# A change to a kernel

A Trainium2 kernel in raw Bass. Each change is traced through the code before it is run; then its result is given, and at the end why.

## The inputs

From the reference program:

~~~python
kernel_name = 'mk_gnn_ffn_d4_gnn_r16_923d71'
~~~

The reference program's inputs, by name, type and shape:

~~~text
x: float32 [625, 512]
src: int32 [10000]
dst: int32 [10000]
edge_attr_128: float32 [10000, 128]
node_vec1: float32 [625, 1]
L0_gnn_eps: float32 []
L0_gnn_W1: float32 [512, 1024]
L0_gnn_b1: float32 [1024]
L0_gnn_g1: float32 [1024]
L0_gnn_be1: float32 [1024]
L0_gnn_W2: float32 [1024, 512]
L0_gnn_b2: float32 [512]
L0_gnn_g2: float32 [512]
L0_gnn_be2: float32 [512]
L0_ffn_router_w: float32 [512, 8]
L0_ffn_w1: float32 [8, 512, 128]
L0_ffn_b1: float32 [8, 128]
L0_ffn_w2: float32 [8, 128, 512]
L0_ffn_b2: float32 [8, 512]
L0_ffn_gamma: float32 [8, 512]
L0_ffn_beta: float32 [8, 512]
L1_gnn_We: float32 [3, 128, 512]
L1_gnn_be: float32 [3, 512]
L1_gnn_eps: float32 [3]
L1_gnn_W1: float32 [3, 512, 512]
L1_gnn_b1: float32 [3, 512]
L1_gnn_W2: float32 [3, 512, 512]
L1_gnn_b2: float32 [3, 512]
L1_gnn_gamma: float32 [3, 512]
L1_gnn_beta: float32 [3, 512]
L1_gnn_Wf: float32 [512, 512]
L1_gnn_bf: float32 [512]
L1_ffn_w_gating: float32 [512, 6]
L1_ffn_gamma: float32 [512]
L1_ffn_w1: float32 [6, 512, 128]
L1_ffn_w2: float32 [6, 128, 512]
L2_gnn_f_w1: float32 [64, 16]
L2_gnn_f_b1: float32 [16]
L2_gnn_f_w2: float32 [16, 16]
L2_gnn_f_b2: float32 [16]
L2_gnn_s1_w: float32 [4, 16, 512]
L2_gnn_s1_b: float32 [4, 512]
L2_gnn_b1_w: float32 [4, 16, 512]
L2_gnn_b1_b: float32 [4, 512]
L2_gnn_wq: float32 [4, 512, 512]
L2_gnn_bq: float32 [4, 512]
L2_gnn_wk: float32 [4, 512, 512]
L2_gnn_bk: float32 [4, 512]
L2_gnn_wv: float32 [4, 512, 512]
L2_gnn_bv: float32 [4, 512]
L2_gnn_wo: float32 [4, 512, 512]
L2_gnn_bo: float32 [4, 512]
L2_gnn_s2_w: float32 [4, 16, 512]
L2_gnn_s2_b: float32 [4, 512]
L2_gnn_b2_w: float32 [4, 16, 512]
L2_gnn_b2_b: float32 [4, 512]
L2_gnn_m_w1: float32 [4, 512, 512]
L2_gnn_m_b1: float32 [4, 512]
L2_gnn_m_w2: float32 [4, 512, 512]
L2_gnn_m_b2: float32 [4, 512]
L2_ffn_router_w: float32 [64, 512]
L2_ffn_bias_corr: float32 [64]
L2_ffn_Wg: float32 [64, 512, 160]
L2_ffn_Wu: float32 [64, 512, 160]
L2_ffn_Wd: float32 [64, 160, 512]
L2_ffn_sWg: float32 [512, 512]
L2_ffn_sWu: float32 [512, 512]
L2_ffn_sWd: float32 [512, 512]
L3_gnn_W1: float32 [512, 512]
L3_gnn_b1: float32 [512]
L3_gnn_W2: float32 [512, 512]
L3_gnn_b2: float32 [512]
L3_ffn_gate_w: float32 [512, 8]
L3_ffn_gate_b: float32 [8]
L3_ffn_w1: float32 [8, 512, 1024]
L3_ffn_b1: float32 [8, 1024]
L3_ffn_w2: float32 [8, 1024, 512]
L3_ffn_b2: float32 [8, 512]
~~~

## The kernel

This version passes the check below. Parts that the changes do not touch are left out, as marked.

~~~python
import concourse.bass as bass
from concourse import mybir
from contextlib import ExitStack
F32 = mybir.dt.float32
BF16 = mybir.dt.bfloat16
I32 = mybir.dt.int32
U32 = mybir.dt.uint32
ALU = mybir.AluOpType
ACT = mybir.ActivationFunctionType
AX = mybir.AxisListType
N, E, D = 625, 10000, 512
R = 125
T = N // R
PARTS = ((0, 112), (112, R))
EC = E // R
HF = 313
# ... lines 17 to 22 stand in the diff
class Chain:
    def __init__(self, engine, sem):
        self.engine, self.sem, self.n = engine, sem, 0
    def mark(self, ins):
# ... lines 27 to 30 left out
    def link(self, ins):
        self.mark(ins)
        self.wait()
# ... lines 34 to 106 left out
def clear_retired(sp, retired):
    for _, by_name in retired:
        for x in by_name.values():
# ... lines 110 to 123 left out
def gather_attributes(nc, pool, p, b, A, slots):
    for t in slots:
        if t >= GATHER_RING:
            pool.wait_ge(p.attr_in[t % GATHER_RING], 16 * (t // GATHER_RING))
        nc.gpsimd.indirect_dma_start(raw_slot(b, t), None, A["edge_attr_128"],
                                     bass.IndirectOffsetOnAxis(ap=b.slot_edge[:, t:t + 1], axis=0))\
            .then_inc(p.attr_in[t % GATHER_RING], 16)
def edges_block(nc, p, b, A):
# ... lines 132 to 138 left out
    G, NG, NB = 10, EC // 10, T
    KR, RG, RR, LG = 6, 4, 3, 4
# ... lines 141 to 159 left out
    with nc.Block(no_gpsimd_drain=True) as block:
# ... lines 161 to 176 left out
        def _(pool):
            nc.gpsimd.iota(b.iota_int[:, :], pattern=[[1, 640]], base=0, channel_multiplier=0).then_inc(s["iota_set"], 1)
            nc.gpsimd.iota(b.eid_int[:, :], pattern=[[1, EC]], base=0, channel_multiplier=EC).then_inc(s["iota_set"], 1)
# ... lines 180 to 182 left out
            nc.gpsimd.affine_select(out=b.tri[:, :], in_=b.tri[:, :], compare_op=ALU.is_gt, fill=0.0,
                                    base=0, pattern=[[1, 128]], channel_multiplier=-1).then_inc(s["constants"], 1)
# ... lines 185 to 187 left out
            nc.gpsimd.affine_select(out=b.ident[:, :], in_=b.ident[:, :], compare_op=ALU.not_equal, fill=1.0,
                                    base=0, pattern=[[-1, 128]], channel_multiplier=1).then_inc(s["pool_done"], 1)
# ... lines 190 to 202 left out
        def _(pe):
# ... lines 204 to 224 left out
            for t in range(NSLOT):
                if t % LG == 0:
                    pe.load(bases[t // LG % 2], b.slot_off[0:1, t:t + LG])
                off = pe.snap(bases[t // LG % 2][t % LG], min_val=0, max_val=(T - 1) * D)
                half = pe.snap(off >> 1, min_val=0, max_val=(T - 1) * D // 2)
                pe.wait_ge(s["key_hot"], t + 1)
                pe.wait_ge(s["row_hot"], t // RG + 1)
                row = row_hot[t // RG % RR][:, t % RG, :]
                nc.tensor.matmul(near_tiles[:, bass.ds(half, 256)], row, key_hot[t % KR][:, 0:256], start=False,
                                 stop=False, skip_group_check=True)
                nc.tensor.matmul(far_tiles[:, bass.ds(off, 384)], row, key_hot[t % KR][:, 256:640], start=False,
# ... lines 236 to 241 left out
        def _(dve):
# ... lines 243 to 251 left out
            for k in range(NB):
                c.mark(v.tensor_scalar(ge[:, k, :], dst, float(R * k), None, ALU.is_ge))
# ... lines 254 to 258 left out
            c.mark(v.tensor_copy(b.iota[:, :], b.iota_int[:, :]))
# ... lines 260 to 263 left out
            c.link(v.tensor_scalar(src_tile, src, float(R), None, ALU.is_ge))
            for k in range(1, NB):
                c.mark(v.scalar_tensor_tensor(dst_in, ge[:, k, :], -float(R), dst_in, ALU.mult, ALU.add))
                if k > 1:
                    c.mark(v.scalar_tensor_tensor(src_tile, src, float(R * k), src_tile, ALU.is_ge, ALU.add))
                c.wait()
            c.mark(v.scalar_tensor_tensor(src_in, src_tile, -float(R), src, ALU.mult, ALU.add))
# ... lines 271 to 305 left out
            c.mark(v.tensor_scalar(place_int[:, 1, :], place_int[:, 0, :], 127, None, ALU.bitwise_and))
# ... lines 307 to 309 left out
            for g in range(NG):
# ... lines 311 to 315 left out
                c.mark(v.tensor_tensor(slot_hot, b.iota[0:R, 0:NSLOT].unsqueeze(1).to_broadcast(wide),
                                       t_of[:, j0:j1].unsqueeze(2).to_broadcast(wide), ALU.is_equal))
                c.link(v.tensor_tensor(place_hot, b.iota[0:R, 0:128].unsqueeze(1).to_broadcast([R, G, 128]),
                                       q_of[:, j0:j1].unsqueeze(2).to_broadcast([R, G, 128]), ALU.is_equal))
# ... lines 320 to 324 left out
            for k in range(NB):
                c.link(v.scalar_tensor_tensor(b.slot_tile[0:R, :], b.iota[0:R, 0:NSLOT], b.few[0:R, 3, k:k + 1],
                                              b.slot_tile[0:R, :], ALU.is_ge, ALU.add))
            c.link(v.tensor_scalar(b.slot_tile[0:R, :], b.slot_tile[0:R, :], float(NB - 1), float(D),
# ... lines 329 to 347 left out
            c.link(v.tensor_scalar(i2, i0, 1023, None, ALU.bitwise_and))
# ... lines 349 to 358 left out
            c.link(v.scalar_tensor_tensor(f1, f0, float(R), f1, ALU.mult, ALU.add))
            c.mark(v.tensor_copy(b.slot_src[:, :], f1))
            for t in range(NSLOT):
                if t >= KR:
                    dve.wait_ge(s["count_mm"], t - KR + 1)
                v.tensor_scalar(key_hot[t % KR], b.iota[:, :], b.slot_key[:, t:t + 1], None, ALU.is_equal)\
# ... lines 365 to 377 left out
        def _(act):
# ... lines 379 to 382 left out
            def distances(g):
                if g >= 2:
                    act.wait_ge(s["row_hot"], g - 1)
                for a in range(RG):
                    nc.scalar.activation(near[g % 2][:, a, :], b.iota[:, 0:R], ACT.Abs,
# ... lines 388 to 403 left out
def l0_gnn_block(nc, p, b, A):
# ... lines 405 to 407 left out
    H1, H2 = 2 * D // 128, D // 128
# ... lines 409 to 562 left out
def l0_ffn_block(nc, p, b, A):
# ... lines 564 to 576 left out
    with nc.Block(no_gpsimd_drain=True) as block:
        @block.sync
        def _(sp):
            sp.dma_start(half[0], A["L0_ffn_gamma"][0:2048].partition_broadcast(128)).then_inc(p.f0_gamma, 16)
            clear_retired(sp, retired)
            sp.wait_ge(s["added"], TD * NE)
# ... lines 583 to 586 left out
        def _(dve):
# ... lines 588 to 596 left out
            def wait_added(e, t):
                if t < TD:
                    dve.wait_ge(s["added"], TD * e + t + 1)
# ... lines 600 to 629 left out
            def accumulate(e):
                for t in range(TD):
                    dve.wait_ge(s["scaled"], e * T + t + 1)
                    if e:
                        dve.wait_ge(s["added"], TD * (e - 1) + t + 1)
                    if e == NE - 1:
                        dve.wait_ge(s["beta_added"], t + 1)
                    v.tensor_tensor(b.X[0:R, t, :], b.X[0:R, t, :], S[e % 3][:, t, :], ALU.add)\
                        .then_inc(s["added"], 1)
# ... lines 639 to 743 left out
def l1_gnn_block(nc, p, b, A, hb):
# ... lines 745 to 756 left out
    NL, GR, HR, PR, G = 3, 12, 8, 3, 4
# ... lines 758 to 796 left out
    with nc.Block(no_gpsimd_drain=True) as block:
        @block.sync
        def _(sp):
            def row(i, name_at, of):
# ... lines 801 to 859 left out
        def _(pool):
            nc.gpsimd.tensor_copy(b.GT[0:32, :], b.ident[0:32, 16:17].to_broadcast([32, NP])).then_inc(s["ones"], 1)
            for layer in range(NL):
                pool.wait_ge(s["hb_stored"], 16 * T * (layer + 1))
                for t in range(NSLOT):
                    if t >= GR:
                        pool.wait_ge(s["sum_mm"], NSLOT * layer + t - GR + 1)
                    nc.gpsimd.indirect_dma_start(
                        edges[t % GR], None, hb,
                        bass.IndirectOffsetOnAxis(ap=b.slot_src[:, t:t + 1], axis=0)).then_inc(arrived[t % GR], 16)
# ... lines 870 to 882 left out
        def _(pe):
# ... lines 884 to 891 left out
            def first(layer, m, bank, group, half):
# ... lines 893 to 921 left out
            def embed(w, rhs, done):
                matmul_columns(nc, b.slot(1), 16, lambda k: w, lambda k: rhs, 1).then_inc(s[done], 1)
# ... lines 924 to 946 left out
            def expert_row(x, t):
# ... lines 948 to 951 left out
                else:
                    pe.wait_ge(s["added"], j - 3)
# ... lines 954 to 1182 left out
        def _(dve):
# ... lines 1184 to 1278 left out
            def expert_added(x, t):
                j = T * x + t
                dve.wait_ge(s["y_mm"], j + 1)
                if x:
                    dve.wait_ge(s["added"], j - T + 1)
                v.scalar_tensor_tensor(b.X[0:R, t, :], b.ps[0:R, 4 + j % 4, :], b.gates[0:R, t, x:x + 1], b.X[0:R, t, :],
                                       ALU.mult, ALU.add).then_inc(s["added"], 1)
# ... lines 1286 to 1315 left out
            for layer in range(NL):
                for t in range(NSLOT):
# ... lines 1318 to 1320 left out
                    v.tensor_scalar(hot[t % HR], b.iota[:, 0:R], b.slot_dst[:, t:t + 1], None, ALU.is_equal)\
# ... lines 1322 to 1355 left out
            for x in range(NE):
                for t in range(T):
                    expert_added(x, t)
                    if x == NE - 1:
                        dve.wait_ge(s["added"], T * x + t + 1)
# ... lines 1361 to 1381 left out
def l2_gnn_block(nc, p, b, A):
# ... lines 1383 to 1390 left out
    P = [b.P[0:R, u, :] for u in range(5)]
# ... lines 1392 to 1407 left out
    with nc.Block(no_gpsimd_drain=True) as block:
        @block.sync
        def _(sp):
# ... lines 1411 to 1414 left out
            for layer in range(NL - 1):
                sb, rows = A["L2_gnn_sb"][layer + 1], A["L2_gnn_rows"][layer + 1]
# ... lines 1417 to 1419 left out
                sp.dma_start(b.RB[:, 0:512], rows[0:512].partition_broadcast(128)).then_inc(p.g2_rows[0], 16)
                sp.wait_ge(s["bo_added"], T * (layer + 1))
                sp.dma_start(b.RB[:, 512:1024], rows[512:1024].partition_broadcast(128)).then_inc(p.g2_rows[1], 16)
# ... lines 1423 to 1429 left out
                sp.dma_start(b.RB[:, 1024:1536], rows[1024:1536].partition_broadcast(128)).then_inc(p.g2_rows[2], 16)
# ... lines 1431 to 1439 left out
        def _(pool):
            def add_row(layer, n, t):
                pool.wait_ge(s["y_ready"], norm(layer, n, t))
                at, done = (512, s["bo_added"]) if n == 0 else (1024, s["mb2_added"])
                ins = nc.gpsimd.tensor_tensor(b.H[0:R, t, :], b.H[0:R, t, :], b.RB[0:R, at:at + D], ALU.add)
# ... lines 1445 to 1448 left out
                ins.then_inc(done, 1)
# ... lines 1450 to 1455 left out
        def _(pe):
# ... lines 1457 to 1462 left out
            def cond(layer, n, t):
# ... lines 1464 to 1467 left out
                for a in range(2):
                    last = nc.tensor.matmul(b.ps[0:R, 6 + a, :], b.GT[:, t * R:(t + 1) * R],
                                            b.affine[n][:, a * D:(a + 1) * D], start=True, stop=True)
# ... lines 1471 to 1478 left out
            def columns(q, i, m, w, group, done):
                acquire(q, i)
                lo, hi = group
                matmul_rows(nc, b.ps[:, i % 4, 0:hi - lo], lambda k: w[:, k, m * 128:(m + 1) * 128],
                            lambda k: b.XT[:, k, lo:hi], KD).then_inc(done, 1)
# ... lines 1484 to 1625 left out
        def _(act):
            def plus_one(layer, n):
                act.wait_ge(p.g2_affine[n], 16 * (layer + 1))
                nc.scalar.activation(b.affine[n][0:32, 0:D], b.affine[n][0:32, 0:D], ACT.Identity,
# ... lines 1630 to 1719 left out
        def _(dve):
# ... lines 1721 to 1756 left out
            def value_out(layer, t):
# ... lines 1758 to 1760 left out
                v.tensor_tensor(b.V[0:R, t, :], b.ps[0:R, 5 - t % 2, :], b.RB[0:R, 0:D], ALU.add).then_inc(s["v_out"], 1)
# ... lines 1762 to 1824 left out
    close_retired(retired)
def l2_experts_block(nc, p, b, A, r):
    retired = retire(p)
    NE, NG, TG, K, NS = r.ne, 8, 4, r.k, r.ns
# ... lines 1829 to 1835 stand in the diff
    units = [(m, lo, hi) for m in range(KD) for lo, hi in ((0, 3 * R), (3 * R, N))]
    pf, lf = (x[:, :, :].rearrange("p t n -> p (t n)") for x in (b.P, b.LOGC))
    ht, vf = (x[:, :, :].rearrange("p t n -> p (t n)") for x in (b.HT, b.V))
    TE = T * NE
# ... lines 1840 to 1843 left out
    picks = table(0, K * TE)
    scores, biased, masked = (by_tile(table(1920 + TE * i)) for i in range(3))
    found, found_int = table(2880, T * K), table(2912, T * K).bitcast(I32)
    in_slot_int, slot_int = (table(2944 + 32 * i, T * K).bitcast(I32) for i in range(2))
    in_slot, slot = (table(3008 + 32 * i, T * K) for i in range(2))
    group_pick = table(2880, TG * T * NG).rearrange("p (k t g) -> p k t g", k=TG, t=T)
    hot = b.RB[0:R, 512:512 + TE]
# ... lines 1851 to 1858 stand in the diff
    place_hot = [lf[0:R, 1408 + 128 * i:1536 + 128 * i] for i in range(RING)]
    slot_value = [lf[0:R, 2176 + 96 * i:2176 + 96 * i + NS] for i in range(RING)]
    row_float = lf[:, 2752:2752 + NS]
    tops, idx, idxf = b.top_val, b.top_idx, b.top_idxf
    DOWN = (0, 1, 2, 3, 5)
    with nc.Block(no_gpsimd_drain=True) as block:
        @block.sync
        def _(sp):
            clear_retired(sp, retired)
            sp.wait_ge(p.f2_stored, 32 * T)
            sp.wait_ge(s["expert"], 1)
            for sl in range(r.early):
                r.load_weights(sp, sl)
# ... lines 1872 to 1883 stand in the diff
                    .then_inc(s["hidden"], 1)
# ... lines 1885 to 1890 stand in the diff
        def _(pe):
            def unit(j):
                m, lo, hi = units[j]
                if j >= 2:
                    pe.wait_ge(s["read"], 2 * (j - 1))
                for i, done in ((0, s["gate_mm"]), (1, s["up_mm"])):
                    matmul_rows(nc, b.ps[:, 2 * (j % 2) + i, 0:hi - lo], lambda k: sW[i][:, k, m * 128:(m + 1) * 128],
                                lambda k: b.XT[:, k, lo:hi], KD).then_inc(done, 1)
            def down(t):
                pe.wait_ge(s["hidden"], 7 if t < 2 else 8)
                matmul_rows(nc, b.ps[0:R, DOWN[t], :], lambda k: b.HT[:, k, t * R:(t + 1) * R],
                            lambda k: sW[2][:, k, :], KD).then_inc(s["down_mm"], 1)
# ... lines 1903 to 1925 left out
            pe.wait_ge(s["first"], 1)
# ... lines 1927 to 1933 left out
            for j in range(T * K):
                pe.wait_ge(s["place_hot"], 2 * (j + 1))
                nc.tensor.matmul(b.ps[:, 7, 0:NS], place_hot[j % RING], slot_value[j % RING],
                                 start=(j == 0), stop=(j == T * K - 1)).then_inc(s["table_mm"], 1)
# ... lines 1938 to 1940 left out
        def _(act):
            act.wait_ge(s["logits"], 1)
            nc.scalar.activation(scores, by_tile(b.ps[0:R, 7, 0:TE]), ACT.Sigmoid).then_inc(s["scores"], 1)
            for j, (m, lo, hi) in enumerate(units):
# ... lines 1945 to 1952 left out
        def _(dve):
# ... lines 1954 to 1967 left out
            def over_places(x):
                return x.unsqueeze(1).to_broadcast([R, K, TE])
            def by_place(x):
                return x.rearrange("p (k a) -> p k a", k=K)
# ... lines 1972 to 1975 left out
            for k in range(TG):
                c.mark(v.tensor_tensor(group_pick[:, k, :, :], b.iota[0:R, 0:NG].unsqueeze(1).to_broadcast([R, T, NG]),
                                       idxf[0:R, :, k:k + 1].to_broadcast([R, T, NG]), ALU.is_equal))
# ... lines 1979 to 1992 left out
            for k in range(K):
                c.mark(v.tensor_tensor(by_tile(picks[:, k * TE:(k + 1) * TE]),
                                       b.iota[0:R, 0:NE].unsqueeze(1).to_broadcast(wide),
                                       idxf[0:R, :, k:k + 1].to_broadcast(wide), ALU.is_equal))
            c.wait()
            v.reduce_sum(hot, picks.rearrange("p (k a) -> p a k", k=K), AX.X).then_inc(s["hot"], 1)
# ... lines 1999 to 2001 left out
            c.link(v.reduce_sum(b.few[0:R, 0, 0:T], r.gates.rearrange("p (k t) -> p t k", k=K), AX.X))
            c.link(v.tensor_scalar(b.few[0:R, 0, 0:T], b.few[0:R, 0, 0:T], 1e-20, None, ALU.add))
            c.link(v.reciprocal(b.few[0:R, 1, 0:T], b.few[0:R, 0, 0:T]))
            c.link(v.tensor_tensor(by_place(r.gates), by_place(r.gates),
                                   b.few[0:R, 1, 0:T].unsqueeze(1).to_broadcast([R, K, T]), ALU.mult))
# ... lines 2007 to 2013 left out
            c.link(v.tensor_copy(first, b.ps[0:NE, 4, 2:3]))
            v.tensor_scalar(diag, b.ident[0:NE, 0:NE], first, 128.0, ALU.mult, ALU.mult).then_inc(s["first"], 1)
            c.link(v.tensor_tensor(ends, first, slots, ALU.add))
            v.tensor_scalar(behind, b.iota[0:NE, 0:NS], ends, None, ALU.is_ge).then_inc(s["behind"], 1)
# ... lines 2018 to 2021 left out
            c.mark(v.tensor_scalar(in_slot_int, found_int, 127, None, ALU.bitwise_and))
            c.link(v.tensor_scalar(slot_int, found_int, 7, None, ALU.arith_shift_right))
            c.mark(v.tensor_copy(in_slot, in_slot_int))
            c.link(v.tensor_copy(slot, slot_int))
# ... lines 2026 to 2032 stand in the diff
                v.tensor_scalar(place_hot[j % RING], b.iota[0:R, 0:128], in_slot[:, j:j + 1], None, ALU.is_equal)\
                    .then_inc(s["place_hot"], 1)
# ... lines 2035 to 2045 stand in the diff
    close_retired(retired)
class Route:
    def __init__(self, nc, b, A, ne, k, ns, rows):
        self.nc, self.b, self.A = nc, b, A
        self.ne, self.k, self.ns, self.rows = ne, k, ns, rows
    def expert(self, sp, sl):
        return sp.value_load(self.b.slot_expert[0:1, sl:sl + 1], min_val=0, max_val=self.ne - 1)
    def weights(self, name, e):
        return self.A[name][bass.ds(e, 1), :, :].rearrange("a p n -> p (a n)")
    def gather(self, pool, sl):
        self.nc.gpsimd.indirect_dma_start(
# ... lines 2057 to 2062 stand in the diff
        super().__init__(nc, b, A, *args)
        at = [2304 * ((u + 3) % self.WR) for u in range(self.WR)]
        self.w_gu = [b.W[:, x:x + self.GU] for x in at]
        self.w_down = [b.W[0:self.HC, x + self.GU:x + 2304] for x in at]
        self.in_rows = [*b.gathered, *(b.V[:, t, :] for t in range(4))]
# ... lines 2068 to 2073 left out
class WideExpertSlots(Route):
    GR, early = 4, 2
    def __init__(self, nc, b, A, *args):
# ... lines 2077 to 2080 left out
        self.in_rows = b.gathered
# ... lines 2082 to 2090 left out
def l2_routed_blocks(nc, p, b, A, r):
    retired = retire(p)
    HE, HC = 160, 80
    NS, WR, GR, YR = r.ns, r.WR, r.GR, 4
# ... lines 2095 to 2097 left out
    w_in, arrived, rows = r.w_in, r.arrived, r.in_rows
    scattered = r.scattered = p.sems(*(f"f2_rows_out{u}" for u in range(YR)))
# ... lines 2100 to 2107 left out
    with nc.Block(no_gpsimd_drain=True) as block:
# ... lines 2109 to 2117 left out
                if sl >= WR:
                    sp.wait_ge(s["y_mm"], sl - WR + 1)
                r.load_weights(sp, sl)
        @block.gpsimd
# ... lines 2122 to 2130 stand in the diff
                    pool.wait_ge(s["x_mm"], sl + 1)
                    r.gather(pool, sl + GR)
        @block.tensor
        def _(pe):
            def rows_transposed(sl):
# ... lines 2136 to 2138 left out
                for k in range(KD):
                    last = nc.tensor.transpose(b.ps[:, sl % 2, k * 128:(k + 1) * 128],
                                               rows[sl % GR][:, k * 128:(k + 1) * 128], b.ident[:, :])
# ... lines 2142 to 2190 left out
        def _(dve):
            v = nc.vector
            for sl in range(NS + 2):
# ... lines 2194 to 2206 left out
                if 0 <= sl - 2 < NS:
                    q = sl - 2
                    dve.wait_ge(s["y_mm"], q + 1)
                    if q >= YR:
                        dve.wait_ge(scattered[q % YR], 16 * (q // YR))
                    v.tensor_scalar(b.result[q % YR][:, :], b.ps[:, 6 + q % 2, :], 1.0, None, ALU.mult).then_inc(s["copied"], 1)
    close_retired(retired)
def l3_block(nc, p, b, A, r2, r3):
    retired = retire(p)
    NE, K, NS, K2 = r3.ne, r3.k, r3.ns, r2.k
    TE = T * NE
    s = semaphores(p, "g3", "chain", "in0", "in1", "in2", "in3", "in4", "summed", "var", "std", "xn_ready", "t_mm", "xt_ready",
                   "deg_mm", "deg_read", "row_summed", "biased", "agg_mm", "agg_ready", "first_mm", "first_read", "second_mm",
                   "var2", "std2", "yn_ready", "t2_mm", "yt_ready", "logits", "hot", "shifted", "exp", "counted", "slots",
                   "base_mm", "base", "behind", "placed", "expert_mm", "expert", "gates_ready", "gates_mm", "gates_out",
                   "place_hot", "table_mm", "node", "row", "b2_mm", "b2_added", "numbered", "values", "b2_zero")
# ... lines 2223 to 2228 left out
    rows = [b.W[0:R, 3072 * t:3072 * (t + 1)].rearrange("p (k d) -> p k d", k=K2) for t in range(T)]
    back = r2.rows[1024:1024 * (K2 + 1), :].rearrange("(k n) d -> n k d", k=K2)
    gate_b, B2 = b.RB[:, 1856:1864], b.RB[:, 1024:1536]
    lf = b.LOGC[:, :, :].rearrange("p t n -> p (t n)")
    def by_tile(x):
        return x.rearrange("p (t e) -> p t e", t=T)
# ... lines 2235 to 2242 stand in the diff
    place_hot = [lf[0:R, 1408 + 128 * i:1536 + 128 * i] for i in range(T * K)]
    slot_value = [lf[0:R, 2688 + 18 * i:2688 + 18 * i + NS] for i in range(T * K)]
    row_float = lf[:, 1312:1312 + NS]
    picks, prod = lf[0:R, 2880:2880 + K * TE], lf[0:R, 2960:2960 + K * TE]
    found, in_slot, slot = (lf[0:R, 3040 + 12 * i:3040 + 12 * i + T * K] for i in range(3))
    found_int, in_slot_int, slot_int = (lf[0:R, 3076 + 12 * i:3076 + 12 * i + T * K].bitcast(I32) for i in range(3))
    hot = lf[0:R, 1340:1340 + TE]
# ... lines 2250 to 2252 left out
    with nc.Block(no_gpsimd_drain=True) as block:
        @block.sync
        def _(sp):
            for u in range(len(r2.scattered)):
                sp.wait_ge(r2.scattered[u], 16 * len(range(u, r2.ns, len(r2.scattered))))
            for t in range(T):
                for lo, hi in PARTS:
                    sp.dma_start(rows[t][lo:hi], back[t * R + lo:t * R + hi, :, :]).then_inc(tile_in[t], 16)
# ... lines 2261 to 2270 left out
                r3.load_first(sp, sl)
                r3.load_second(sp, sl)
            sp.wait_ge(p.f3_stored, 32 * T)
            sp.wait_ge(s["row"], 1)
# ... lines 2275 to 2286 stand in the diff
            for t in range(T):
                pool.wait_ge(s["xn_ready"], t + 1)
                nc.gpsimd.tensor_tensor(b.X[0:R, t, :], b.X[0:R, t, :], b.RB[0:R, 0:D], ALU.add).then_inc(s["biased"], 1)
            pool.wait_ge(p.f3_stored, 32 * T)
            pool.wait_ge(s["node"], 1)
# ... lines 2292 to 2294 left out
        def _(pe):
# ... lines 2296 to 2374 left out
            pe.wait_ge(s["base"], 1)
# ... lines 2376 to 2385 left out
            for j in range(T * K):
                pe.wait_ge(s["place_hot"], 2 * (j + 1))
                nc.tensor.matmul(b.ps[:, 1, 0:NS], place_hot[j], slot_value[j], start=(j == 0), stop=(j == T * K - 1))\
# ... lines 2389 to 2395 left out
        def _(act):
# ... lines 2397 to 2399 left out
            def columns_out(done, ready, t):
                act.wait_ge(s[done], t + 1)
# ... lines 2402 to 2407 left out
            for m, slot in enumerate((0, 1, 3, 2)):
# ... lines 2409 to 2421 left out
        def _(dve):
            c = Chain(dve, s["chain"])
            v = nc.vector
            def variance(t, done):
                c.link(v.bn_stats(b.stats[0:R, t, :], b.X[0:R, t, :]))
                v.bn_aggr(b.mv[0:R, t, :], b.stats[0:R, t, :]).then_inc(s[done], 1)
# ... lines 2428 to 2433 left out
            def gathered_back(t):
                dve.wait_ge(tile_in[t], 32)
                for k in range(K2):
                    if k:
                        dve.wait_ge(s["summed"], K2 * t + k)
                    v.scalar_tensor_tensor(b.X[0:R, t, :], rows[t][:, k, :], r2.gates[:, k * T + t:k * T + t + 1],
# ... lines 2440 to 2474 left out
            for k in range(K):
                c.mark(v.tensor_tensor(by_tile(picks[:, k * TE:(k + 1) * TE]),
                                       b.iota[0:R, 0:NE].unsqueeze(1).to_broadcast([R, T, NE]),
                                       idxf[0:R, :, k:k + 1].to_broadcast([R, T, NE]), ALU.is_equal))
# ... lines 2479 to 2491 left out
            c.link(v.tensor_copy(base, b.ps[0:NE, 5, 2:3]))
            v.tensor_scalar(diag, b.ident[0:NE, 0:NE], base, 128.0, ALU.mult, ALU.mult).then_inc(s["base"], 1)
            c.link(v.tensor_tensor(ends, base, slots, ALU.add))
            v.tensor_scalar(behind, b.iota[0:NE, 0:NS], ends, None, ALU.is_ge).then_inc(s["behind"], 1)
            c.link(v.tensor_tensor(r3.gates[:, T:2 * T], r3.gates[:, 0:T], b.few[0:R, 1, 0:T], ALU.mult))
            dve.wait_ge(s["placed"], 1)
            c.link(v.tensor_tensor(by_place(prod), by_place(picks), b.ps[0:R, 0, 0:TE].unsqueeze(1).to_broadcast([R, K, TE]),
# ... lines 2499 to 2501 left out
            c.mark(v.tensor_scalar(in_slot_int, found_int, 127, None, ALU.bitwise_and))
            c.link(v.tensor_scalar(slot_int, found_int, 7, None, ALU.arith_shift_right))
            c.mark(v.tensor_copy(in_slot, in_slot_int))
            c.link(v.tensor_copy(slot, slot_int))
# ... lines 2506 to 2512 stand in the diff
            v.tensor_tensor(gates.rearrange("p t e -> p (t e)"), prod[:, 0:TE], prod[:, TE:2 * TE], ALU.add)\
                .then_inc(s["gates_ready"], 1)
            for j in range(T * K):
                v.tensor_scalar(place_hot[j], b.iota[0:R, 0:128], in_slot[:, j:j + 1], None, ALU.is_equal)\
                    .then_inc(s["place_hot"], 1)
# ... lines 2518 to 2528 stand in the diff
    close_retired(retired)
def l3_routed_block(nc, p, b, A, r):
    NS, U, GR, YR, H2 = r.ns, 2, r.GR, 4, 2 * D // 128
    s = semaphores(p, "f3x", "x_mm", "xt_ready", "hidden_mm", "hidden_ready", "y_mm", "copied")
    w1_in, w2_in, arrived = r.w1_in, r.w2_in, r.arrived
    scattered = r.scattered = p.sems(*(f"f3_rows_out{u}" for u in range(YR)))
# ... lines 2535 to 2539 left out
    with nc.Block(no_gpsimd_drain=True) as block:
# ... lines 2541 to 2544 left out
                r.load_first(sp, sl)
                sp.wait_ge(s["y_mm"], sl - U + 1)
                r.load_second(sp, sl)
        @block.gpsimd
# ... lines 2549 to 2557 stand in the diff
        @block.tensor
        def _(pe):
            def rows_transposed(sl):
                pe.wait_ge(arrived[sl % GR], 16 * (sl // GR + 1))
                if sl:
                    pe.wait_ge(s["xt_ready"], sl)
                for k in range(KD):
                    last = nc.tensor.transpose(b.ps[:, 0, k * 128:(k + 1) * 128],
                                               r.in_rows[sl % GR][:, k * 128:(k + 1) * 128], b.ident[:, :])
# ... lines 2567 to 2597 left out
        def _(dve):
# ... lines 2599 to 2606 left out
            for sl in range(NS):
# ... lines 2608 to 2610 left out
                if sl >= YR:
                    dve.wait_ge(scattered[sl % YR], 16 * (sl // YR))
                v.tensor_scalar(b.result[sl % YR][:, :], b.ps[:, 6 + sl % U, :], 1.0, None, ALU.mult)\
                    .then_inc(s["copied"], 1)
def output_block(nc, p, b, r, out):
# ... lines 2616 to 2618 left out
    rows = [b.V[0:R, t, :] for t in range(T)], [b.H[0:R, t, :] for t in range(T)]
    with nc.Block(no_gpsimd_drain=True) as block:
        @block.sync
        def _(sp):
            for u in range(len(r.scattered)):
                sp.wait_ge(r.scattered[u], 16 * len(range(u, r.ns, len(r.scattered))))
            for t in range(T):
                for k in range(r.k):
                    at = 1024 * (k + 1) + t * R
                    for lo, hi in PARTS:
                        sp.dma_start(rows[k][t][lo:hi], r.rows[at + lo:at + hi, :]).then_inc(tile_in[t], 16)
            for t in range(T):
                sp.wait_ge(s["summed"], r.k * (t + 1))
                for lo, hi in PARTS:
                    sp.dma_start(out[lo:hi, t * D:(t + 1) * D], b.X[lo:hi, t, :]).then_inc(stored, 16)
            sp.wait_ge(stored, 32 * T)
        @block.vector
        def _(dve):
            for t in range(T):
                dve.wait_ge(tile_in[t], 32 * r.k)
                for k in range(r.k):
                    if k:
                        dve.wait_ge(s["summed"], r.k * t + k)
                    nc.vector.scalar_tensor_tensor(b.X[0:R, t, :], rows[k][t], r.gates[:, k * T + t:k * T + t + 1],
# ... lines 2643 to 2645 left out
def build(nc, A, out, hb, route2, route3):
    ctx = ExitStack()
    with ctx:
# ... lines 2649 to 2651 left out
        b.ps = ctx.enter_context(nc.psum_tensor("ps", [128, 8, 512], F32))
        b.slot = lambda j: b.ps[:, 2 * j:2 * j + 2, :]
        b.X = sb("X", [128, T, D])
        b.XN = sb("XN", [128, T, D])
        b.H = sb("H", [128, T, D])
        b.V = sb("V", [128, T, D])
# ... lines 2658 to 2668 left out
        b.iota = sb("iota", [128, 640])
        b.iota_int = b.V[:, 0:2, :].rearrange("p a n -> p (a n)")[:, 0:640].bitcast(I32)
        b.idx_int = b.V[:, 2, 0:2 * EC].bitcast(I32).rearrange("p (a n) -> p a n", a=2)
        b.eid_int = b.V[:, 3, 0:EC].bitcast(I32)
# ... lines 2673 to 2696 left out
        b.few, b.few_int = sb("few", [128, 5, T]), sb("few_int", [128, 2, T], I32)
        b.row_has = sb("row_has", [128, T])
        b.smax, b.nmax, b.den = sb("smax", [128, 20]), sb("nmax", [128, 20]), sb("den", [128, 20])
        b.scatter_idx = [sb(f"scatter_idx{u}", [128, 1], I32) for u in range(SLOT_UNROLL)]
        b.gather_idx = [sb(f"gather_idx{u}", [128, 1], I32) for u in range(SLOT_UNROLL)]
# ... lines 2702 to 2704 left out
        pf, lf = (x[:, :, :].rearrange("p t n -> p (t n)") for x in (b.P, b.LOGC))
        b.hot = [pf[:, 128 * u:128 * u + R] for u in range(SLOT_UNROLL)]
        b.attr = [pf[:, 512 + 128 * u:640 + 128 * u] for u in range(SLOT_UNROLL)]
        b.eid = lf[:, 128:128 + EC]
        b.slot_src, b.slot_edge, b.slot_off = (lf[:, 512 + 128 * i:512 + 128 * i + NSLOT].bitcast(I32) for i in range(3))
        b.slot_dst = lf[:, 896:896 + NSLOT]
        b.idx = lf[:, 1024:1024 + 2 * EC].rearrange("p (a j) -> p a j", a=2)
        b.result = b.message
        b.slot_node, b.slot_row, b.slot_expert = (lf[:, 128 * i:128 * i + 92].bitcast(I32) for i in range(3))
        b.slot_weight = lf[:, 384:384 + 92]
# ... lines 2715 to 2726 left out
        b.place = take(3 * EC).bitcast(I32).rearrange("p (a j) -> p a j", a=3)
        b.slot_tile = take(NSLOT)
        b.slot_int = take(4 * NSLOT).bitcast(I32).rearrange("p (a j) -> p a j", a=4)
# ... lines 2730 to 2743 left out
def _layout(inputs):
# ... lines 2745 to 2747 left out
    def rows(x):
# ... lines 2749 to 2759 left out
    out = {
        "x": a["x"].reshape(T, R, D).transpose(1, 0, 2).reshape(R, T * D),
        "src": a["src"].reshape(R, EC), "dst": a["dst"].reshape(R, EC),
        "edge_attr_128": a["edge_attr_128"], "node_vec1": a["node_vec1"].reshape(-1),
        "cols": np.concatenate(cols, axis=1),
        "L0_gnn_eps": a["L0_gnn_eps"].reshape(1), "L0_gnn_W1": rows(a["L0_gnn_W1"]), "L0_gnn_W2": rows(a["L0_gnn_W2"]),
        "L0_ffn_router_w": rows(a["L0_ffn_router_w"]), "L0_ffn_beta": a["L0_ffn_beta"],
        "L0_ffn_b2": a["L0_ffn_b2"], "L0_ffn_gamma": a["L0_ffn_gamma"].reshape(-1),
        "L0_ffn_w1": np.concatenate([rows(w) for w in a["L0_ffn_w1"]], axis=1),
        "L0_ffn_w2": np.concatenate(list(a["L0_ffn_w2"]), axis=1),
        "L1_gnn_rows": np.concatenate([a["L1_gnn_be"], a["L1_gnn_b2"], a["L1_gnn_gamma"], a["L1_gnn_beta"]], axis=1),
        "L1_gnn_eps": a["L1_gnn_eps"], "L1_gnn_We": a["L1_gnn_We"],
        "L1_gnn_W12": np.stack([np.concatenate([rows(a["L1_gnn_W1"][i]), rows(a["L1_gnn_W2"][i])], axis=1)
                                for i in range(3)]),
        "L1_gnn_b1": np.stack([col(x) for x in a["L1_gnn_b1"]]),
        "L1_gnn_Wf": rows(a["L1_gnn_Wf"]), "L1_gnn_bf": a["L1_gnn_bf"],
        "L1_ffn_w_gating": rows(a["L1_ffn_w_gating"]), "L1_ffn_gamma": a["L1_ffn_gamma"],
        "L1_ffn_w1": np.concatenate([rows(w) for w in a["L1_ffn_w1"]], axis=1),
        "L1_ffn_w2": np.concatenate(list(a["L1_ffn_w2"]), axis=1),
        "L2_gnn_f_w1": a["L2_gnn_f_w1"], "L2_gnn_f_w2": a["L2_gnn_f_w2"],
        "L2_gnn_sb": np.concatenate([np.concatenate([a[f"L2_gnn_{n}_w"], a[f"L2_gnn_{n}_b"][:, None, :]], axis=1)
                                     for n in ("s1", "b1", "s2", "b2")], axis=2),
        "L2_gnn_Wqkv": np.stack([np.concatenate([rows(a[f"L2_gnn_w{n}"][i]) for n in "qkv"], axis=1)
                                 for i in range(4)]),
        "L2_gnn_cols": np.stack([np.concatenate([col(a[f"L2_gnn_{n}"][i]) for n in ("bq", "bk", "m_b1")], axis=1)
                                 for i in range(4)]),
        "L2_gnn_rows": np.concatenate([a["L2_gnn_bv"], a["L2_gnn_bo"], a["L2_gnn_m_b2"]], axis=1),
        "L2_gnn_wo": np.stack([rows(w) for w in a["L2_gnn_wo"]]),
        "L2_gnn_Wm": np.stack([np.concatenate([rows(a["L2_gnn_m_w1"][i]), rows(a["L2_gnn_m_w2"][i])], axis=1)
                               for i in range(4)]),
        "L2_ffn_router_w": rows(a["L2_ffn_router_w"].T), "L2_ffn_bias_corr": a["L2_ffn_bias_corr"],
        "L2_ffn_sW": np.concatenate([rows(a[f"L2_ffn_{n}"]) for n in ("sWg", "sWu", "sWd")], axis=1),
        "L3_gnn_W12": np.concatenate([rows(a["L3_gnn_W1"].T), rows(a["L3_gnn_W2"].T)], axis=1),
        "L3_gnn_b12": np.concatenate([a["L3_gnn_b1"], a["L3_gnn_b2"]]),
        "L3_ffn_gate_w": rows(a["L3_ffn_gate_w"]), "L3_ffn_gate_b": a["L3_ffn_gate_b"], "L3_ffn_b2": a["L3_ffn_b2"],
        "L3_ffn_w1": np.stack([rows(w) for w in a["L3_ffn_w1"]]),
        "L3_ffn_w2": np.stack([rows(w) for w in a["L3_ffn_w2"]]),
        "L2_ffn_Wgu": np.stack([rows(np.concatenate([a["L2_ffn_Wg"][e], a["L2_ffn_Wu"][e]], axis=1))
                                for e in range(64)]),
        "L2_ffn_Wd": a["L2_ffn_Wd"].reshape(64, 2, 80, D).transpose(0, 2, 1, 3).reshape(64, 80, 2 * D),
# ... lines 2800 to 2802 left out
def kernel(**inputs):
# ... lines 2804 to 2806 left out
    nc = bacc.Bacc("TRN2", target_bir_lowering=False, num_devices=1)
    arrays = {f"in_{k}": v for k, v in _layout(inputs).items()}
    A = {k[3:]: nc.dram_tensor(k, v.shape, mybir.dt.from_np(v.dtype), kind="ExternalInput").ap()
         for k, v in arrays.items()}
# ... lines 2811 to 2819 stand in the diff
    got = np.asarray(r.results[0]["out"])
    return got.reshape(R, T, D).transpose(1, 0, 2).reshape(N, D)
~~~

## The check

Each version is built for the chip and then run in the instruction-level simulator with its race detector on. The run must end, and the outputs must be finite and agree with the reference within bounds. A version can fail by a data race, a semaphore race, a deadlock, NaN or inf, wrong values, a read of memory that it has not written, or a refusal by the build. The simulator fills memory that was never written with NaN and refuses most reads of bytes that still belong to an earlier tile.

## Change 1, to the kernel above

~~~diff
--- before.py
+++ after.py
@@ -17,6 +17,7 @@
 NP = 2 * HF
 KD = D // 128
 NSLOT = 84
+NOWHERE = 16384
 SLOT_UNROLL = 4
 TINY, HUGE = 1e-30, 1e30
 TWO_PI = 6.283185307179586
@@ -1829,7 +1830,7 @@
     RING = 6
     s = semaphores(p, "f2", "chain", "logits", "scores", "gate_mm", "up_mm", "silu", "read", "hidden", "hot", "counted",
                    "slots", "first_mm", "first", "behind", "placed", "expert_mm", "expert", "place_hot", "table_mm", "node",
-                   "row", "down_mm", "added", "numbered", "values")
+                   "row", "down_mm", "added", "numbered", "values", "cleared")
     r.w_in = p.sems(*(f"f2_w_in{u}" for u in range(r.WR)))
     r.arrived = p.sems(*(f"f2_rows_in{u}" for u in range(r.GR)))
     sW = [b.W[:, 2048 * i:2048 * (i + 1)].rearrange("p (k n) -> p k n", k=KD) for i in range(3)]
@@ -1851,8 +1852,6 @@
     prod = ht[0:R, 2560:2560 + K * TE]
     up = [vf[:, 384 * i:384 * (i + 1)] for i in range(2)]
     value, value_int = lf[0:R, 512:512 + T * K], lf[0:R, 544:544 + T * K].bitcast(I32)
-    dump_int, dump, empty, entry_int = (lf[:, 640 + 128 * i:640 + 128 * i + NS] for i in range(4))
-    dump_int, entry_int = dump_int.bitcast(I32), entry_int.bitcast(I32)
     slots, slots_int, slots_sh = lf[0:NE, 1152:1153], lf[0:NE, 1154:1155].bitcast(I32), lf[0:NE, 1156:1157].bitcast(I32)
     first, ends = lf[0:NE, 1158:1159], lf[0:NE, 1160:1161]
     diag, behind = lf[0:NE, 1216:1216 + NE], lf[0:NE, 1280:1280 + NS]
@@ -1872,12 +1871,12 @@
             sp.wait_ge(s["row"], 1)
         @block.gpsimd
         def _(pool):
-            nc.gpsimd.iota(value_int, pattern=[[1024, K], [R, T]], base=1024, channel_multiplier=1).then_inc(s["numbered"], 1)
-            nc.gpsimd.iota(dump_int, pattern=[[128, NS]], base=1024 * (K + 1), channel_multiplier=1)\
+            nc.gpsimd.iota(value_int, pattern=[[1024, K], [R, T]], base=1024 - NOWHERE, channel_multiplier=1)\
                 .then_inc(s["numbered"], 1)
-            pool.wait_ge(s["numbered"], 2)
+            pool.wait_ge(s["numbered"], 1)
             nc.gpsimd.tensor_copy(value, value_int).then_inc(s["values"], 1)
-            nc.gpsimd.tensor_copy(dump, dump_int).then_inc(s["values"], 1)
+            for x in (*r.in_rows[0:4], vf[:, 375:384], vf[:, 759:2048]):
+                nc.gpsimd.memset(x, 0.0).then_inc(s["cleared"], 1)
             for j, (m, lo, hi) in enumerate(units):
                 pool.wait_ge(s["read"], 2 * (j + 1))
                 nc.gpsimd.tensor_tensor(b.HT[:, m, lo:hi], b.HT[:, m, lo:hi], up[j % 2][:, 0:hi - lo], ALU.mult)\
@@ -1885,6 +1884,7 @@
             pool.wait_ge(s["hidden"], len(units))
             pool.wait_ge(p.f2_stored, 32 * T)
             pool.wait_ge(s["node"], 1)
+            pool.wait_ge(s["cleared"], 6)
             for sl in range(r.GR):
                 r.gather(pool, sl)
         @block.tensor
@@ -2026,7 +2026,7 @@
             dve.wait_ge(s["expert_mm"], 1)
             c.link(v.tensor_scalar(b.slot_weight[:, 0:NS], b.ps[:, 4, 128:128 + NS], float(NE - 1), None, ALU.min))
             v.tensor_copy(b.slot_expert[:, 0:NS], b.slot_weight[:, 0:NS]).then_inc(s["expert"], 1)
-            dve.wait_ge(s["values"], 2)
+            dve.wait_ge(s["values"], 1)
             for j in range(T * K):
                 if j >= RING:
                     dve.wait_ge(s["table_mm"], j - RING + 1)
@@ -2035,11 +2035,11 @@
                 v.tensor_scalar(slot_value[j % RING], b.iota[0:R, 0:NS], slot[:, j:j + 1], value[:, j:j + 1],
                                 ALU.is_equal, ALU.mult).then_inc(s["place_hot"], 1)
             dve.wait_ge(s["table_mm"], T * K)
-            c.link(v.tensor_copy(entry_int, b.ps[:, 7, 0:NS]))
-            v.tensor_scalar(b.slot_node[:, 0:NS], entry_int, 1023, None, ALU.bitwise_and).then_inc(s["node"], 1)
-            c.link(v.scalar_tensor_tensor(empty, b.ps[:, 7, 0:NS], 0.0, dump, ALU.is_equal, ALU.mult))
-            c.link(v.tensor_tensor(row_float, b.ps[:, 7, 0:NS], empty, ALU.add))
+            c.link(v.tensor_scalar(row_float, b.ps[:, 7, 0:NS], float(NOWHERE), None, ALU.add))
             v.tensor_copy(b.slot_row[:, 0:NS], row_float).then_inc(s["row"], 1)
+            dve.wait_ge(s["row"], 1)
+            v.tensor_scalar(b.slot_node[:, 0:NS], b.slot_row[:, 0:NS], 1023 + NOWHERE, None, ALU.bitwise_and)\
+                .then_inc(s["node"], 1)
             for t in range(T):
                 dve.wait_ge(s["down_mm"], t + 1)
                 v.tensor_tensor(b.X[0:R, t, :], b.X[0:R, t, :], b.ps[0:R, DOWN[t], :], ALU.add).then_inc(s["added"], 1)
@@ -2057,6 +2057,10 @@
             self.in_rows[sl % self.GR], None, self.b.node_rows,
             bass.IndirectOffsetOnAxis(ap=self.b.slot_node[:, sl:sl + 1], axis=0), bounds_check=N - 1,
             oob_is_err=False).then_inc(self.arrived[sl % self.GR], 16)
+    def scatter(self, pool, sl, out, done):
+        self.nc.gpsimd.indirect_dma_start(
+            self.rows, bass.IndirectOffsetOnAxis(ap=self.b.slot_row[:, sl:sl + 1], axis=0), out, None,
+            bounds_check=1024 * (self.k + 1) - 1, oob_is_err=False).then_inc(done, 16)
 class ExpertSlots(Route):
     WR, GR, GU, HC, early = 7, 8, KD * 320, 80, 4
     def __init__(self, nc, b, A, *args):
@@ -2122,9 +2126,7 @@
         def _(pool):
             def scatter(sl):
                 pool.wait_ge(s["copied"], sl + 1)
-                nc.gpsimd.indirect_dma_start(
-                    r.rows, bass.IndirectOffsetOnAxis(ap=b.slot_row[:, sl:sl + 1], axis=0),
-                    b.result[sl % YR][:, :], None).then_inc(scattered[sl % YR], 16)
+                r.scatter(pool, sl, b.result[sl % YR][:, :], scattered[sl % YR])
             for sl in range(NS):
                 scatter(sl)
                 if sl + GR < NS:
@@ -2235,8 +2237,6 @@
     def by_place(x):
         return x.rearrange("p (k a) -> p k a", k=K)
     value, value_int = lf[0:R, 512:512 + T * K], lf[0:R, 544:544 + T * K].bitcast(I32)
-    dump_int, dump, empty, entry_int = (lf[:, 640 + 128 * i:640 + 128 * i + NS] for i in range(4))
-    dump_int, entry_int = dump_int.bitcast(I32), entry_int.bitcast(I32)
     slots, slots_int, slots_sh = lf[0:NE, 1152:1153], lf[0:NE, 1154:1155].bitcast(I32), lf[0:NE, 1156:1157].bitcast(I32)
     base, ends = lf[0:NE, 1158:1159], lf[0:NE, 1160:1161]
     diag, behind = lf[0:NE, 1216:1216 + NE], lf[0:NE, 1280:1280 + NS]
@@ -2275,12 +2275,10 @@
         @block.gpsimd
         def _(pool):
             nc.gpsimd.memset(B2, 0.0).then_inc(s["b2_zero"], 1)
-            nc.gpsimd.iota(value_int, pattern=[[1024, K], [R, T]], base=1024, channel_multiplier=1).then_inc(s["numbered"], 1)
-            nc.gpsimd.iota(dump_int, pattern=[[128, NS]], base=1024 * (K + 1), channel_multiplier=1)\
+            nc.gpsimd.iota(value_int, pattern=[[1024, K], [R, T]], base=1024 - NOWHERE, channel_multiplier=1)\
                 .then_inc(s["numbered"], 1)
-            pool.wait_ge(s["numbered"], 2)
+            pool.wait_ge(s["numbered"], 1)
             nc.gpsimd.tensor_copy(value, value_int).then_inc(s["values"], 1)
-            nc.gpsimd.tensor_copy(dump, dump_int).then_inc(s["values"], 1)
             pool.wait_ge(p.g3_rows, 16)
             nc.gpsimd.tensor_tensor(b.RB[:, 0:D], b.RB[:, 0:D], b.RB[:, D:2 * D], ALU.add).then_inc(s["row_summed"], 1)
             pool.wait_ge(s["row_summed"], 1)
@@ -2506,7 +2504,7 @@
             dve.wait_ge(s["expert_mm"], 1)
             c.link(v.tensor_scalar(b.slot_weight[:, 0:NS], b.ps[:, 5, 128:128 + NS], float(NE - 1), None, ALU.min))
             v.tensor_copy(b.slot_expert[:, 0:NS], b.slot_weight[:, 0:NS]).then_inc(s["expert"], 1)
-            dve.wait_ge(s["values"], 2)
+            dve.wait_ge(s["values"], 1)
             c.link(v.tensor_tensor(by_place(prod).rearrange("p k (t e) -> p (k t) e", e=NE),
                                    by_place(picks).rearrange("p k (t e) -> p (k t) e", e=NE),
                                    r3.gates.unsqueeze(2).to_broadcast([R, K * T, NE]), ALU.mult))
@@ -2518,11 +2516,11 @@
                 v.tensor_scalar(slot_value[j], b.iota[0:R, 0:NS], slot[:, j:j + 1], value[:, j:j + 1],
                                 ALU.is_equal, ALU.mult).then_inc(s["place_hot"], 1)
             dve.wait_ge(s["table_mm"], T * K)
-            c.link(v.tensor_copy(entry_int, b.ps[:, 1, 0:NS]))
-            v.tensor_scalar(b.slot_node[:, 0:NS], entry_int, 1023, None, ALU.bitwise_and).then_inc(s["node"], 1)
-            c.link(v.scalar_tensor_tensor(empty, b.ps[:, 1, 0:NS], 0.0, dump, ALU.is_equal, ALU.mult))
-            c.link(v.tensor_tensor(row_float, b.ps[:, 1, 0:NS], empty, ALU.add))
+            c.link(v.tensor_scalar(row_float, b.ps[:, 1, 0:NS], float(NOWHERE), None, ALU.add))
             v.tensor_copy(b.slot_row[:, 0:NS], row_float).then_inc(s["row"], 1)
+            dve.wait_ge(s["row"], 1)
+            v.tensor_scalar(b.slot_node[:, 0:NS], b.slot_row[:, 0:NS], 1023 + NOWHERE, None, ALU.bitwise_and)\
+                .then_inc(s["node"], 1)
             for t in range(T):
                 dve.wait_ge(s["b2_mm"], t + 1)
                 v.tensor_tensor(b.X[0:R, t, :], b.X[0:R, t, :], b.ps[0:R, B2_BANKS[t], :], ALU.add).then_inc(s["b2_added"], 1)
@@ -2549,9 +2547,7 @@
         def _(pool):
             for sl in range(NS):
                 pool.wait_ge(s["copied"], sl + 1)
-                nc.gpsimd.indirect_dma_start(
-                    r.rows, bass.IndirectOffsetOnAxis(ap=b.slot_row[:, sl:sl + 1], axis=0),
-                    b.result[sl % YR][:, :], None).then_inc(scattered[sl % YR], 16)
+                r.scatter(pool, sl, b.result[sl % YR][:, :], scattered[sl % YR])
                 if sl + GR < NS:
                     pool.wait_ge(s["x_mm"], sl + 1)
                     r.gather(pool, sl + GR)
@@ -2811,9 +2807,9 @@
     out = nc.dram_tensor("out", (R, T * D), F32, kind="ExternalOutput").ap()
     hb = nc.dram_tensor("node_rows", (N, D), F32).ap()
     routes = []
-    for i, (ne, k, ns, first) in enumerate(((64, 6, 92, 7 * 1024), (8, 2, 18, 3 * 1024))):
+    for i, (ne, k, ns) in enumerate(((64, 6, 92), (8, 2, 18))):
         assert ns * 128 >= k * N + ne * 127 - 127
-        rows = nc.dram_tensor(f"result_rows{i}", (first + ns * 128, D), F32).ap()
+        rows = nc.dram_tensor(f"result_rows{i}", (1024 * (k + 1), D), F32).ap()
         routes.append((ne, k, ns, rows))
     build(nc, A, out, hb, *routes)
     r = run_bass_kernel_spmd(nc, [arrays], core_ids=[0])
~~~

### Trace

1. The diff, in order.
- `NOWHERE = 16384` is new, and so is the semaphore `cleared`.
- The experts block loses `dump`, `empty` and `entry_int` in `lf`.
- Its Pool code biases `value_int` by -16384, drops one iota and one copy, and adds six memsets over `r.in_rows[0:4]`, `vf[:, 375:384]` and `vf[:, 759:2048]`. It also adds a wait on `cleared`.
- Its Vector code waits for `values` 1, forms `row_float` from PSUM bank 7, then `slot_row`, then `slot_node`.
- `Route.scatter` is new, with a bounds check, and both routed blocks call it.
- `l3_block` gets the same edits on bank 1, without clears.
- The DRAM result tables shrink to `1024 * (k + 1)` rows.

2. Do the numbers still identify rows? For L2, k=0, t=0, p=0 the value is 1024-16384 = -15360, and adding 16384 gives 1024. A middle one, k=2, t=3, p=10, gives 3072+375+10 = 3457. The last, k=5, t=4, p=124, gives 6144+500+124 = 6768. An empty entry sums zeros (some are -0.0) and becomes 16384. All are integers far below 2^24, so fp32 holds them.

3. `slot_node` takes `slot_row & 17407`. 1024 gives 0; 3457 gives 385; 6768 gives 624; 16384 stays 16384. The gather has `bounds_check=N - 1`, so 16384 is skipped and the old bytes of that partition remain. The mask is applied to int32, and the Trainium skill's page on DVE scalar operands says the bit-vector path passes raw bits exactly. The arithmetic holds.

4. Can a result be lost or land outside? The scatter bound is 7167 for L2 and 3071 for L3, equal to the last row of each smaller table. Real rows end at 6768 and 2672. The readers take `r2.rows[1024:7168]` at n below 625, and in `output_block` at most 2048+625. Each (k, node) pair has its own entry, so everything read has been written; the removed dump rows were never read back.

5. Semaphore counts. `numbered` has one increment and a wait for 1. `values` has one, and both Vector waits were lowered to 1. `cleared` gets 4+2 = 6 increments and a wait for 6. `row` gets one; the Vector engine waits for it before reading `slot_row`, which covers the same-engine read after write. `node` now comes after `row`, and the Pool gathers wait for `node`. The Vector wait on `row` depends on the copy issued just before it, so there is no cycle.

6. Do the memsets collide with `up`? `up[0]` is vf 0 to 383 and `up[1]` is vf 384 to 767. Units alternate widths 375 and 250, so Pool reads vf[0:375] on even j and vf[384:634] on odd j. The cleared ranges 375 to 383 and 759 to 2047 touch neither. The gathers into V wait for `hidden` at 8 as well as `cleared`, so later DMA writes are ordered behind both. The definition of `b.gathered` is left out, so an alias with live data cannot be judged.

7. What do skipped rows hold on first use? For `ExpertSlots`, `in_rows` 0 to 3 are `b.gathered`, all cleared. Rows 4 to 7 are V[:, 0..3], that is vf[0:2048]. vf[0:375] and vf[384:634] hold `up` data, and the clears cover 375 to 384 and 759 to 2048. The columns 634 to 758 are covered by neither, since odd units are 250 wide and not 375. They lie in `in_rows[5]`, V[:, 1, :].

8. Who wrote vf[634:759] before? Partitions 0 to 124 get `b.V[0:R, t, :]` in `value_out`. On all 128 partitions the `iota_int` view of vf[0:640] was written by Pool in `edges_block`. That leaves columns 640 to 758 on partitions 125 to 127. Slot 5 will often have these partitions empty, with 3750 rows over 64 experts. The printed lines show no direct writer.

9. Other full-partition users of V may stand in left-out lines. `l1_gnn_block` gathers into `edges[t % GR]` with GR = 12, each tile [128, 512], over all partitions and without a bounds check. The buffers of `edges` are not printed. Four gathered tiles, four `message` tiles and four of V would make twelve, which is a possibility only. `half[0]`, a 2048-column broadcast to 128 partitions, is likewise unplaced. If none lies on V, the skipped rows of slot 5 carry NaN into the transpose. The hole is real; whether it is unwritten memory stays open.

10. Slots 8 and on reuse buffers after `x_mm`, so a skipped row holds an earlier slot's finite row or a clear. L3 uses `b.gathered` with GR = 4, written on all 128 partitions before, so its skipped rows are likely finite too. Their results have row 16384 and are dropped by the scatter. Each output row depends on its own input row, so finite leftovers do not change values.

11. Operands: Pool memsets target SBUF only, and the Vector PSUM read has one tensor input and an SBUF output. Both are legal.

12. Weighing: index arithmetic, bounds, counts and order all close. The riskiest new access is the transpose of slot 5 over vf[640:759], partitions 125 to 127. No printed line closes it fully; lifelong reuse of V by full-partition gathers would. The forecast is a narrow pass, with NaN as the main alternative.

Verdict before the run: it passes the check (chance of passing: 56 in 100).

### Result

The version produced NaN or inf.

~~~text
NonfiniteError: ps has 357 nan elements, 0.54473876953125%
~~~

## Trying a fix

Steps 7 to 9 found it. The 357 NaN elements of `ps` are 3 partitions, 125 to 127, times the 119 columns 640 to 758. A [128, 512] bank has 65536 elements, so 357 is 0.5447 percent. The clears must also cover what 250-wide units leave unwritten.

~~~diff
--- before.py
+++ after.py
@@ -1876,5 +1876,5 @@
             pool.wait_ge(s["numbered"], 1)
             nc.gpsimd.tensor_copy(value, value_int).then_inc(s["values"], 1)
-            for x in (*r.in_rows[0:4], vf[:, 375:384], vf[:, 759:2048]):
+            for x in (*r.in_rows[0:4], vf[:, 375:384], vf[:, 634:2048]):
                 nc.gpsimd.memset(x, 0.0).then_inc(s["cleared"], 1)
             for j, (m, lo, hi) in enumerate(units):
~~~

The clears now meet the odd units' `up[1]` range, vf[384:634], exactly, so every column of V[:, 0..3] is written before the gathers. Six memsets still give `cleared` 6. The new columns 634 to 758 lie outside both ranges that Pool reads. The main risk is a left-out line that uses these columns of V during this block, or a later fault that the NaN hid. Chance of passing: 90 in 100.

The patched version passed the check.

The patch cures the fault: the pass confirms that the wider clear fills the hole, and it was not run on a chip. It gives up nothing of the change, and `cleared` still counts six. The cause misplaces the NaNs: "of `ps` are 3 partitions, 125 to 127" names the source positions in V. After the transpose they fill partitions 0 to 118 of `ps`, at three columns. No other printed place needs mending.

## Why change 1 failed

The rule, from the check's text, is that unwritten memory holds NaN. In the passing kernel an empty entry was 0, `entry_int & 1023` gave node 0, and the gather wrote all 128 partitions, so no old byte was read.

On a chip (not run) those bytes are leftovers. The row's result is dropped by the scatter, and the count shows no spread in the simulator.

The trace in hindsight. Steps 7 and 8 found the place exactly. Step 9 rightly left open who wrote it, and the NaNs show that no earlier full-partition write lay there. Step 12 then went wrong: step 9's "a possibility only" became the ground for a pass, though no printed line writes those bytes.

The change itself spoke against that. It clears the rest of `in_rows[5]` and later rows from 759, and the evident reason is that skipped partitions show old bytes. The bound 759 fits `up[1]` at 375 wide plus start 384, while odd units use 250. The hole should have decided the forecast.

Step 10's claim that a skipped row from slot 8 on holds "an earlier slot's finite row or a clear" is also false for this buffer in the failing version, since slot 13 may skip the same partitions. Its conclusion for L3 stands, because `b.gathered` lies in `b.QT`, which `l3_block` writes on all 128 partitions before its gathers. The patched version passed, so no second fault was hidden from the check.

To carry over. When a gather starts to skip out-of-bounds rows, each reused buffer must be written on all 128 partitions and every column before its first full read. Compare the cleared ranges with the columns really used by the scratch data in between.
